# A change to a kernel

A Trainium2 kernel in raw Bass. Each change is traced through the code before it is run; then its result is given, and at the end why.

## The inputs

From the reference program:

~~~python
kernel_name = 'mk_conv_seq_d2_conv_nchw128_r2_a7c1d2'
~~~

The reference program's inputs, by name, type and shape:

~~~text
x: float32 [4, 64, 32, 32]
L0_conv_norm_w: float32 [64]
L0_conv_norm_b: float32 [64]
L0_conv_Wq: float32 [64, 64]
L0_conv_bq: float32 [64]
L0_conv_Wk: float32 [64, 64]
L0_conv_bk: float32 [64]
L0_conv_Wv: float32 [64, 64]
L0_conv_bv: float32 [64]
L0_conv_Wo: float32 [64, 64]
L0_conv_bo: float32 [64]
L1_conv_gamma: float32 [64]
L1_conv_beta: float32 [64]
L1_conv_wq: float32 [64, 64]
L1_conv_bq: float32 [64]
L1_conv_wk: float32 [64, 64]
L1_conv_bk: float32 [64]
L1_conv_wv: float32 [64, 64]
L1_conv_bv: float32 [64]
L1_conv_wo: float32 [64, 64]
L1_conv_bo: float32 [64]
~~~

## The kernel

This version passes the check below.

~~~python
from contextlib import ExitStack
import concourse.bass as bass
from concourse import mybir
ALU = mybir.AluOpType
ACT = mybir.ActivationFunctionType
AX = mybir.AxisListType
F32 = mybir.dt.float32
F32R = mybir.dt.float32r
P = 128
WA, WB, WVO, NORM_W, NORM_B, BIAS_QK, EPS = 0, P, 2 * P, 3 * P, 3 * P + 1, 3 * P + 2, 3 * P + 3
UNIT_COLS = 3 * P + 4
VAL_T, OUT_W, BIAS_O, BIAS_V = UNIT_COLS, UNIT_COLS + P, UNIT_COLS + 2 * P, UNIT_COLS + 2 * P + 1
LAYER_COLS = UNIT_COLS + 2 * P + 2
LAYERS = 2
RING = 3
MAX_LEAD = 3
def attention_pair(nc, x, layer_params, consts, out):
    B, _, HALF = x.shape
    C = P // 2
    N = 2 * HALF
    TILES = N // P
    UNITS = LAYERS * B
    ADDS = TILES - 1
    SCALE = float(C) ** -0.5
    LAST_LOOP = UNITS - 2
    assert LAST_LOOP % RING == 0 and B == RING + 1
    with ExitStack() as ctx:
        def sb(name, shape, dt=F32):
            return ctx.enter_context(nc.sbuf_tensor(name, shape, dt))
        def psum(name, shape):
            return ctx.enter_context(nc.psum_tensor(name, shape, F32))
        def sem(name):
            return ctx.enter_context(nc.semaphore(name))
        xs = sb("xs", [P, ((LAYERS + 1) * B + 1) * HALF])
        layer = [sb(f"layer{n}", [P, LAYER_COLS]) for n in range(LAYERS)]
        cur = layer[0]
        const_sb = sb("const_sb", [P, 2 * P])
        ident, group_mean = const_sb[:, 0:P], const_sb[:, P:2 * P]
        ones = sb("ones", [P, C])
        started = sb("started", [P, 6])
        minus_half = sb("minus_half", [P, 1])
        out_const = sb("out_const", [P, UNITS + 1])
        stats6 = sb("stats6", [P, 6])
        means, sq_devs = stats6[:, 1::3], stats6[:, 2::3]
        mean_sum = sb("mean_sum", [P, 1])
        mean_dev = sb("mean_dev", [P, 2])
        dev_sq = sb("dev_sq", [P, 2])
        var_about = sb("var_about", [P, 2])
        var_eps = sb("var_eps", [P, 1])
        rstd = sb("rstd", [P, 1])
        gain = sb("gain", [P, 1])
        neg_shift = sb("neg_shift", [P, 1])
        h = sb("h", [P, HALF])
        qk_hi = sb("qk_hi", [P, N], F32R)
        qk_lo = sb("qk_lo", [P, N], F32R)
        q_both = [sb(f"q_both{b}", [P, N], F32R) for b in range(RING)]
        k_twice = [sb(f"k_twice{b}", [P, N], F32R) for b in range(RING)]
        q_max = [sb(f"q_max{b}", [P, N], F32R) for b in range(RING)]
        k_low = [sb(f"k_low{b}", [P, N], F32R) for b in range(RING)]
        vals = [sb(f"vals{b}", [P, HALF]) for b in range(RING)]
        neg_max = [sb(f"neg_max{b}", [P, TILES]) for b in range(RING)]
        max_rows = sb("max_rows", [TILES, P], F32R)
        probs = [sb(f"probs{t}", [P, N]) for t in range(TILES)]
        prob_sum = [sb(f"prob_sum{b}", [P, N]) for b in range(RING)]
        attn = sb("attn", [P, HALF])
        den = sb("den", [P, HALF])
        rden = sb("rden", [P, HALF])
        scaled = sb("scaled", [P, HALF])
        ps_scores = [psum(f"ps_scores{b}", [P, N]) for b in range(2)]
        ps_max = psum("ps_max", [P, N])
        ps_attn = psum("ps_attn", [P, HALF])
        ps_misc = psum("ps_misc", [P, HALF])
        x_in = [sem(f"x_in{b}") for b in range(B)]
        params_in = [sem(f"params_in{n}") for n in range(LAYERS)]
        consts_in = sem("consts_in")
        filled = sem("filled")
        setup_mm = sem("setup_mm")
        setup_done = sem("setup_done")
        gn_step = sem("gn_step")
        group_stat = sem("group_stat")
        var_ready = sem("var_ready")
        rstd_ready = sem("rstd_ready")
        h_ready = sem("h_ready")
        qk_ready = sem("qk_ready")
        hi_done = sem("hi_done")
        lo_done = sem("lo_done")
        spread = [sem(f"spread{b}") for b in range(RING)]
        v_ready = sem("v_ready")
        v_copied = sem("v_copied")
        max_mm = sem("max_mm")
        max_done = sem("max_done")
        max_turned = sem("max_turned")
        max_staged = sem("max_staged")
        max_in = [sem(f"max_in{b}") for b in range(RING)]
        scores_ready = sem("scores_ready")
        exp_done = sem("exp_done")
        probs_read = sem("probs_read")
        probs_added = sem("probs_added")
        attn_copied = sem("attn_copied")
        den_ready = sem("den_ready")
        den_copied = sem("den_copied")
        rden_done = sem("rden_done")
        scaled_done = sem("scaled_done")
        final_done = sem("final_done")
        stored = sem("stored")
        low_zero = sem("low_zero")
        layer_switched = sem("layer_switched")
        CHUNKS = 4
        GN = 8
        SPREADS = 12
        def slot(unit):
            return bass.ds((unit + 1) * HALF, HALF)
        def slot_part(unit, part):
            return bass.ds((unit + 1) * HALF + part * (HALF // 2), HALF // 2)
        def halves():
            return (slice(0, HALF), slice(HALF, N))
        block = ctx.enter_context(nc.Block())
        def in_ring(r, i, d):
            return (r + d) % RING, i + (r + d) // RING
        @block.sync
        def _(sp):
            for half in range(2):
                rows = slice(half * C, half * C + C)
                sp.dma_start(xs[rows, HALF:2 * HALF], x[0, rows, :]).then_inc(x_in[0], 16)
            sp.dma_start(const_sb[:, :], consts).then_inc(consts_in, 16)
            for b in range(1, B):
                sp.dma_start(xs[:, (b + 1) * HALF:(b + 2) * HALF], x[b]).then_inc(x_in[b], 16)
            def spread_qk(unit, b, unit_before_done):
                if unit_before_done is not None:
                    sp.wait_ge(scores_ready, unit_before_done)
                for half, cols in enumerate(halves()):
                    sp.wait_ge(hi_done, 2 * unit + half + 1)
                    moves = [(q_both[b][0:C, cols], qk_hi[0:C, cols]), (q_max[b][0:C, cols], qk_hi[0:C, cols]),
                             (k_twice[b][0:C, cols], qk_hi[C:P, cols]), (k_twice[b][C:P, cols], qk_hi[C:P, cols]),
                             (q_both[b][C:P, cols], qk_lo[0:C, cols]), (k_low[b][0:C, cols], qk_lo[C:P, cols])]
                    for n, (dst, src) in enumerate(moves):
                        if n == 4:
                            sp.wait_ge(lo_done, 2 * unit + half + 1)
                        sp.dma_start(dst.bitcast(F32), src.bitcast(F32)).then_inc(spread[b], 16)
            def place_max(unit, b):
                sp.wait_ge(max_staged, unit + 1)
                row = q_max[b][C:C + 1, :].bitcast(F32).rearrange("p (t n) -> p t n", t=TILES)
                sp.dma_start(row, max_rows[:, :].bitcast(F32)).then_inc(max_in[b], 16)
            def window(w, r, prep, nxt):
                if prep:
                    spread_qk(w + 2, (r + 2) % RING, TILES * w + 1)
                if nxt:
                    place_max(w + 1, (r + 1) % RING)
            sp.wait_ge(filled, RING)
            spread_qk(0, 0, None)
            spread_qk(1, 1, None)
            place_max(0, 0)
            with sp.Fori(0, LAST_LOOP // RING) as i:
                for r in range(RING):
                    window(i * RING + r, r, True, True)
            window(UNITS - 2, 0, False, True)
            for image in range(B):
                unit = UNITS - B + image
                sp.wait_ge(final_done, 2 * (unit + 1) + 1)
                s = (unit + B + 1) * HALF
                sp.dma_start(out[image], xs[:, s:s + HALF]).then_inc(stored, 16)
            sp.wait_ge(stored, 16 * B)
        @block.gpsimd
        def _(pool):
            pool.memset(ones[:, :], 1.0).then_inc(probs_added, ADDS)
            pool.wait_ge(probs_added, ADDS)
            pool.memset(minus_half[:, :], -0.5).then_inc(probs_read, TILES)
            pool.wait_ge(probs_read, TILES)
            def root(unit):
                pool.wait_ge(var_ready, unit + 1)
                pool.tensor_tensor(rstd[:, :], var_eps[:, :], minus_half[:, :], ALU.pow).then_inc(rstd_ready, 1)
            def add(w, b, t):
                pool.wait_ge(exp_done, TILES * w + t + 2)
                first = probs[0] if t == 1 else prob_sum[b]
                pool.wait_ge(probs_added, ADDS * (w + 1) + t - 1)
                pool.tensor_tensor(prob_sum[b][:, :], first[:, :], probs[t][:, :], ALU.add).then_inc(probs_added, 1)
            def window(w, r, prep):
                for t in range(1, TILES):
                    add(w, r, t)
                    if t == 1 and prep:
                        root(w + 2)
            root(0)
            root(1)
            with pool.Fori(0, LAST_LOOP // RING) as i:
                for r in range(RING):
                    window(i * RING + r, r, True)
            for w in range(LAST_LOOP, UNITS):
                window(w, w % RING, False)
        @block.scalar
        def _(act):
            for n in range(LAYERS):
                act.dma_start(layer[n][:, :], layer_params[n]).then_inc(params_in[n], 16)
            def qk_high(unit, half, before):
                if half == 0 and before:
                    act.wait_ge(spread[before[0]], 16 * SPREADS * (before[1] + 1))
                act.wait_ge(qk_ready, 2 * unit + half + 1)
                act.activation(qk_hi[:, halves()[half]], ps_misc[:, :], ACT.Identity,
                               bias=cur[:, BIAS_QK:BIAS_QK + 1]).then_inc(hi_done, 1)
            def copy_v(unit, b):
                act.wait_ge(v_ready, unit + 1)
                act.activation(vals[b][:, :], ps_misc[:, :], ACT.Copy).then_inc(v_copied, 1)
            def stage_max(unit, before):
                if before:
                    act.wait_ge(max_in[before[0]], 16 * (before[1] + 1))
                act.wait_ge(max_turned, unit + 1)
                act.activation(max_rows[:, :], ps_misc[0:TILES, 0:P], ACT.Copy).then_inc(max_staged, 1)
            def copy_den(unit):
                act.wait_ge(den_ready, unit + 1)
                act.wait_ge(rden_done, (unit + 1) * CHUNKS + 1)
                act.activation(den[:, :], ps_misc[:, :], ACT.Copy).then_inc(den_copied, 1)
            def exp(unit, t):
                act.wait_ge(scores_ready, TILES * unit + t + 1)
                act.wait_ge(probs_read, TILES * unit + t + 1)
                act.wait_ge(probs_added, ADDS * unit + max(t, 1))
                act.activation(probs[t][:, :], ps_scores[t % 2][:, :], ACT.Exp, scale=SCALE).then_inc(exp_done, 1)
            def copy_attn(unit):
                act.wait_ge(probs_read, TILES * (unit + 2))
                act.wait_ge(final_done, 2 * unit + 1)
                act.activation(attn[:, :], ps_attn[:, :], ACT.Copy).then_inc(attn_copied, 1)
            def window(w, r, i, prep, nxt, more):
                for t in range(TILES):
                    if t + 1 < TILES:
                        exp(w, t + 1)
                    elif more:
                        exp(w + 1, 0)
                    if prep and t == 2:
                        qk_high(w + 2, 0, in_ring(r, i, 1))
                        qk_high(w + 2, 1, None)
                    if prep and t == 3:
                        copy_v(w + 2, (r + 2) % RING)
                    if t == 4:
                        if isinstance(w, int) or r:
                            copy_den(w - 1)
                        else:
                            with act.If(i > 0):
                                copy_den(w - 1)
                    if nxt and t == 5:
                        stage_max(w + 1, in_ring(r, i, 0))
                copy_attn(w)
            for u in range(2):
                qk_high(u, 0, (0, 0) if u else None)
                qk_high(u, 1, None)
                copy_v(u, u)
            stage_max(0, None)
            exp(0, 0)
            with act.Fori(0, LAST_LOOP // RING) as i:
                for r in range(RING):
                    window(i * RING + r, r, i, True, True, True)
            for w in range(LAST_LOOP, UNITS):
                window(w, w % RING, w // RING, False, w + 1 < UNITS, w + 1 < UNITS)
            copy_den(UNITS - 1)
        @block.vector
        def _(dve):
            def gn_stats(unit):
                dve.bn_stats(stats6[:, :], xs[:, slot(unit)]).then_inc(gn_step, 1)
                dve.wait_ge(gn_step, GN * unit + 1)
                dve.tensor_tensor(mean_sum[:, :], means[:, 0:1], means[:, 1:2], ALU.add).then_inc(gn_step, 1)
            def gn_about(unit):
                dve.wait_ge(group_stat, 2 * unit + 1)
                dve.tensor_scalar(mean_dev[:, :], means, ps_misc[:, 0:1], None, ALU.subtract).then_inc(gn_step, 1)
                dve.wait_ge(gn_step, GN * unit + 3)
                dve.tensor_tensor(dev_sq[:, :], mean_dev[:, :], mean_dev[:, :], ALU.mult).then_inc(gn_step, 1)
                dve.wait_ge(gn_step, GN * unit + 4)
                dve.scalar_tensor_tensor(out=var_about[:, :], in0=sq_devs, scalar=2.0 / HALF, in1=dev_sq[:, :],
                                         op0=ALU.mult, op1=ALU.add).then_inc(gn_step, 1)
            def gn_var(unit):
                dve.wait_ge(group_stat, 2 * unit + 2)
                dve.tensor_scalar(var_eps[:, :], ps_misc[:, 1:2], cur[:, EPS:EPS + 1], None, ALU.add).then_inc(var_ready, 1)
            def gn_apply(unit):
                dve.wait_ge(rstd_ready, unit + 1)
                dve.tensor_tensor(gain[:, :], rstd[:, :], cur[:, NORM_W:NORM_W + 1], ALU.mult).then_inc(gn_step, 1)
                dve.wait_ge(gn_step, GN * unit + 6)
                dve.scalar_tensor_tensor(out=neg_shift[:, :], in0=ps_misc[:, 0:1], scalar=gain[:, :],
                                         in1=cur[:, NORM_B:NORM_B + 1], op0=ALU.mult, op1=ALU.subtract).then_inc(gn_step, 1)
                dve.wait_ge(gn_step, GN * unit + 7)
                dve.wait_ge(v_copied, unit)
                dve.tensor_scalar(h[:, :], xs[:, slot(unit)], gain[:, :], neg_shift[:, :],
                                  ALU.mult, ALU.subtract).then_inc(gn_step, 1)
            def qk_low(unit, half):
                cols = halves()[half]
                dve.wait_ge(hi_done, 2 * unit + half + 1)
                dve.scalar_tensor_tensor(out=qk_lo[:, cols], in0=ps_misc[:, :], scalar=cur[:, BIAS_QK:BIAS_QK + 1],
                                         in1=qk_hi[:, cols].bitcast(F32), op0=ALU.add,
                                         op1=ALU.subtract).then_inc(lo_done, 1)
            def row_max(unit, b, t):
                dve.wait_ge(max_mm, TILES * unit + t + 1)
                dve.tensor_reduce(neg_max[b][:, t:t + 1], ps_max[:, :], AX.X, ALU.max, negate=True).then_inc(max_done, 1)
            def reciprocal(unit, chunk):
                cols = slice(chunk * HALF // CHUNKS, (chunk + 1) * HALF // CHUNKS)
                if chunk == 0:
                    dve.wait_ge(den_copied, unit + 2)
                dve.reciprocal(rden[:, cols], den[:, cols]).then_inc(rden_done, 1)
            def final(unit, part):
                cols = slice(part * HALF // 2, (part + 1) * HALF // 2)
                dve.wait_ge(attn_copied, unit + 2)
                dve.wait_ge(rden_done, (unit + 1) * CHUNKS + (part + 1) * CHUNKS // 2 + 1)
                dve.tensor_tensor(scaled[:, cols], attn[:, cols], rden[:, cols], ALU.mult).then_inc(scaled_done, 1)
                dve.wait_ge(scaled_done, 2 * (unit + 1) + part + 1)
                dve.scalar_tensor_tensor(out=xs[:, slot_part(unit + B, part)], in0=scaled[:, cols],
                                         scalar=out_const[:, bass.ds(unit + 1, 1)], in1=xs[:, slot_part(unit, part)],
                                         op0=ALU.add, op1=ALU.add).then_inc(final_done, 1)
            def finish(unit, t):
                if t >= 4:
                    reciprocal(unit, t - 4)
                if t == 6:
                    final(unit, 0)
                if t == 7:
                    final(unit, 1)
            def window(w, r, i, prep, nxt):
                if prep and r == RING - 1:
                    dve.wait_ge(v_copied, w + 2)
                    dve.wait_ge(setup_done, 2 * LAYERS)
                    dve.tensor_copy(cur[:, 0:UNIT_COLS], layer[1][:, 0:UNIT_COLS]).then_inc(layer_switched, 1)
                for t in range(TILES):
                    m = t + MAX_LEAD
                    if prep and t == 0:
                        gn_stats(w + 2)
                    if prep and t == 1:
                        gn_var(w + 2)
                    if m < TILES and nxt:
                        row_max(w + 1, (r + 1) % RING, m)
                    elif m >= TILES and prep:
                        row_max(w + 2, (r + 2) % RING, m - TILES)
                    if prep and t == 0:
                        if r == RING - 1:
                            dve.wait_ge(layer_switched, i + 1)
                        gn_about(w + 2)
                    if prep and t == 1:
                        gn_apply(w + 2)
                    if prep and t == 2:
                        qk_low(w + 2, 0)
                        qk_low(w + 2, 1)
                    if t >= 4:
                        if isinstance(w, int) or r:
                            finish(w - 1, t)
                        else:
                            with dve.If(i > 0):
                                finish(w - 1, t)
                dve.wait_ge(final_done, 2 * w + 1)
            def setup(n):
                dve.wait_ge(setup_mm, n + 1)
                dve.wait_ge(params_in[n], 16)
                for half in range(2):
                    rows = slice(half * C, half * C + C)
                    dve.tensor_copy(layer[n][rows, WVO + half * C:WVO + half * C + C], ps_misc[rows, 0:C])
                dve.tensor_scalar(out_const[:, n * B + 1:(n + 1) * B + 1], ones[:, 0:B], ps_misc[:, C:C + 1],
                                  layer[n][:, BIAS_O:BIAS_O + 1], ALU.mult, ALU.add).then_inc(setup_done, 1)
                dve.memset(layer[n][:, EPS:EPS + 1], (1e-5, 1e-6)[n]).then_inc(setup_done, 1)
            starts = ((exp_done, 1), (attn_copied, 1), (den_copied, 1), (final_done, 1),
                      (rden_done, CHUNKS + 1), (scaled_done, 2))
            for n, (semaphore, value) in enumerate(starts):
                dve.memset(started[:, n:n + 1], 0.0).then_inc(semaphore, value)
            for b in range(RING):
                dve.memset(k_low[b][C:P, :].bitcast(F32), 0.0).then_inc(low_zero, 1)
                dve.memset(q_max[b][C:P, :].bitcast(F32), 0.0).then_inc(low_zero, 1)
            dve.wait_ge(low_zero, 2 * RING)
            for b in range(RING):
                dve.memset(k_low[b][C:C + 1, :].bitcast(F32), 1.0).then_inc(filled, 1)
            dve.wait_ge(probs_added, ADDS)
            setup(0)
            for u in range(2):
                dve.wait_ge(x_in[u], 32 if u == 0 else 16)
                dve.wait_ge(setup_done, 2)
                gn_stats(u)
                gn_about(u)
                gn_var(u)
                gn_apply(u)
                qk_low(u, 0)
                qk_low(u, 1)
            setup(1)
            for t in range(TILES):
                row_max(0, 0, t)
            for t in range(MAX_LEAD):
                row_max(1, 1, t)
            for b in range(2, B):
                dve.wait_ge(x_in[b], 16)
            with dve.Fori(0, LAST_LOOP // RING) as i:
                for r in range(RING):
                    window(i * RING + r, r, i, True, True)
            for w in range(LAST_LOOP, UNITS):
                window(w, w % RING, w // RING, False, w + 1 < UNITS)
            for t in range(4, TILES):
                finish(UNITS - 1, t)
        @block.tensor
        def _(pe):
            def group_mean_of(unit):
                pe.wait_ge(gn_step, GN * unit + 2)
                pe.matmul(ps_misc[:, 0:1], group_mean, mean_sum[:, :], start=True, stop=True).then_inc(group_stat, 1)
            def group_var_of(unit):
                pe.wait_ge(gn_step, GN * unit + 5)
                for parity in range(2):
                    mm = pe.matmul(ps_misc[:, 1:2], group_mean, var_about[:, parity:parity + 1],
                                   start=(parity == 0), stop=(parity == 1))
                mm.then_inc(group_stat, 1)
            def project_qk(unit, half):
                if half == 0:
                    pe.wait_ge(gn_step, GN * unit + 8)
                else:
                    pe.wait_ge(lo_done, 2 * unit + 1)
                w = cur[:, (WA, WB)[half]:(WA, WB)[half] + P]
                pe.matmul(ps_misc[:, :], w, h[:, :], start=True, stop=True).then_inc(qk_ready, 1)
            def project_v(unit):
                pe.wait_ge(lo_done, 2 * unit + 2)
                for j in range(HALF // P):
                    cols = slice(j * P, (j + 1) * P)
                    mm = pe.matmul(ps_misc[:, cols], h[:, cols], cur[:, WVO:WVO + P], start=True, stop=True)
                mm.then_inc(v_ready, 1)
            def max_scores(unit, b, rounds, t):
                if t == 0:
                    pe.wait_ge(spread[b], 16 * SPREADS * (rounds + 1))
                pe.wait_ge(max_done, TILES * unit + t)
                for cols in halves():
                    mm = pe.matmul(ps_max[:, cols], q_both[b][:, t * P:(t + 1) * P], k_twice[b][:, cols],
                                   start=True, stop=True)
                mm.then_inc(max_mm, 1)
            def turn_max(unit, b):
                pe.wait_ge(max_done, TILES * (unit + 1))
                if not (isinstance(unit, int) and unit == 0):
                    pe.wait_ge(v_copied, min(unit + 2, UNITS) if isinstance(unit, int) else unit + 2)
                    pe.wait_ge(den_copied, unit)
                pe.transpose(ps_misc[0:TILES, 0:P], neg_max[b][:, :], ident).then_inc(max_turned, 1)
            def scores(unit, b, rounds, t):
                if t == 0:
                    pe.wait_ge(spread[b], 16 * SPREADS * (rounds + 1))
                    pe.wait_ge(max_in[b], 16 * (rounds + 1))
                if not (isinstance(unit, int) and unit == 0 and t < 2):
                    pe.wait_ge(exp_done, TILES * unit + t)
                keys = slice(t * P, (t + 1) * P)
                ps = ps_scores[t % 2]
                for cols in halves():
                    pe.matmul(ps[:, cols], k_twice[b][:, keys], q_both[b][:, cols], start=True, stop=False)
                for cols in halves():
                    mm = pe.matmul(ps[:, cols], k_low[b][:, keys], q_max[b][:, cols], start=False, stop=True)
                mm.then_inc(scores_ready, 1)
            def values(unit, b, t):
                if t == 0:
                    pe.wait_ge(v_copied, unit + 1)
                    pe.wait_ge(attn_copied, unit + 1)
                pe.wait_ge(exp_done, TILES * unit + t + 2)
                half, j = divmod(t, TILES // 2)
                v = vals[b][:, j * P + half * C:j * P + half * C + C]
                for n, cols in enumerate(halves()):
                    mm = pe.matmul(ps_attn[n * C:(n + 1) * C, :], v, probs[t][:, cols],
                                   start=(t == 0), stop=(t == TILES - 1))
                mm.then_inc(probs_read, 1)
            def denominators(unit, b):
                pe.wait_ge(probs_added, ADDS * (unit + 2))
                pe.wait_ge(v_copied, min(unit + 4, UNITS) if isinstance(unit, int) else unit + 4)
                for n, cols in enumerate(halves()):
                    mm = pe.matmul(ps_misc[n * C:(n + 1) * C, :], ones[:, :], prob_sum[b][:, cols],
                                   start=True, stop=True)
                mm.then_inc(den_ready, 1)
            def window(w, r, i, prep, nxt):
                for t in range(TILES):
                    if t + 1 < TILES:
                        scores(w, *in_ring(r, i, 0), t + 1)
                    elif nxt:
                        scores(w + 1, *in_ring(r, i, 1), 0)
                    if prep and t == 0:
                        pe.wait_ge(max_staged, w + 1)
                        group_mean_of(w + 2)
                    if prep and t == 1:
                        group_var_of(w + 2)
                    if prep and t == 2:
                        project_qk(w + 2, 0)
                    if t == 4:
                        if isinstance(w, int) or r:
                            denominators(w - 1, (r - 1) % RING)
                        else:
                            with pe.If(i > 0):
                                denominators(w - 1, (r - 1) % RING)
                    m = t + MAX_LEAD
                    if m < TILES and nxt:
                        max_scores(w + 1, *in_ring(r, i, 1), m)
                    elif m >= TILES and prep:
                        max_scores(w + 2, *in_ring(r, i, 2), m - TILES)
                    if prep and t == 3:
                        project_v(w + 2)
                    if nxt and t == 5:
                        turn_max(w + 1, (r + 1) % RING)
                    values(w, r, t)
                    if prep and t == 2:
                        project_qk(w + 2, 1)
            def setup(n):
                p = layer[n]
                pe.wait_ge(params_in[n], 16)
                pe.matmul(ps_misc[:, 0:C], p[0:C, VAL_T:VAL_T + P], p[0:C, OUT_W:OUT_W + C], start=True, stop=True)
                pe.matmul(ps_misc[:, C:C + 1], p[0:C, OUT_W:OUT_W + P], p[0:C, BIAS_V:BIAS_V + 1],
                          start=True, stop=True).then_inc(setup_mm, 1)
            pe.wait_ge(consts_in, 16)
            setup(0)
            for u in range(2):
                pe.wait_ge(setup_done, 2)
                if u:
                    pe.wait_ge(v_copied, u)
                group_mean_of(u)
                group_var_of(u)
                project_qk(u, 0)
                project_qk(u, 1)
                project_v(u)
            pe.wait_ge(v_copied, 2)
            setup(1)
            for t in range(TILES):
                max_scores(0, 0, 0, t)
            pe.wait_ge(setup_done, 4)
            turn_max(0, 0)
            for t in range(MAX_LEAD):
                max_scores(1, 1, 0, t)
            scores(0, 0, 0, 0)
            with pe.Fori(0, LAST_LOOP // RING) as i:
                for r in range(RING):
                    window(i * RING + r, r, i, True, True)
            for w in range(LAST_LOOP, UNITS):
                window(w, w % RING, w // RING, False, w + 1 < UNITS)
            pe.wait_ge(den_copied, UNITS)
            denominators(UNITS - 1, (UNITS - 1) % RING)
def pack_layer(np, wq, wk, bq, bk, v_rows, o_cols, bv, bo, norm_w, norm_b):
    C = wq.shape[0]
    p = np.zeros((P, LAYER_COLS), wq.dtype)
    for half, at in enumerate((WA, WB)):
        rows = slice(half * C, half * C + C)
        p[rows, at:at + C] = wq
        p[rows, at + C:at + P] = wk
        p[rows, NORM_W] = norm_w
        p[rows, NORM_B] = norm_b
        p[rows, BIAS_QK] = (bq, bk)[half]
        p[rows, BIAS_O] = bo
        p[0:C, VAL_T + half * C:VAL_T + half * C + C] = v_rows
        p[0:C, OUT_W + half * C:OUT_W + half * C + C] = o_cols
    p[0:C, BIAS_V] = bv
    return p
def kernel(**inputs):
    import numpy as np
    import concourse.bacc as bacc
    from concourse.bass_utils import run_bass_kernel_spmd
    a = {k: np.asarray(v) for k, v in inputs.items()}
    x = a["x"]
    B, C, H, W = x.shape
    half = H * W // 2
    xh = np.ascontiguousarray(x.reshape(B, C, 2, half).transpose(0, 2, 1, 3).reshape(B, 2 * C, half))
    g0 = lambda n: a["L0_conv_" + n]
    g1 = lambda n: a["L1_conv_" + n]
    layers = np.stack([
        pack_layer(np, g0("Wq"), g0("Wk"), g0("bq"), g0("bk"), g0("Wv").T, g0("Wo"), g0("bv"), g0("bo"),
                   g0("norm_w"), g0("norm_b")),
        pack_layer(np, g1("wq").T, g1("wk").T, g1("bq"), g1("bk"), g1("wv"), g1("wo").T, g1("bv"), g1("bo"),
                   g1("gamma"), g1("beta")),
    ])
    per_group = C // 32
    group = np.arange(P) % C // per_group
    consts = np.concatenate([np.eye(P), (group[:, None] == group[None, :]) / (4 * per_group)], 1).astype(np.float32)
    nc = bacc.Bacc("TRN2", target_bir_lowering=False, num_devices=1)
    arrays = {"x_dram": xh, "layers_dram": layers, "consts_dram": consts}
    aps = [nc.dram_tensor(k, v.shape, F32, kind="ExternalInput").ap() for k, v in arrays.items()]
    out = nc.dram_tensor("out_dram", xh.shape, F32, kind="ExternalOutput").ap()
    attention_pair(nc, *aps, out)
    r = run_bass_kernel_spmd(nc, [arrays], core_ids=[0])
    got = r.results[0]["out_dram"]
    return got.reshape(B, 2, C, half).transpose(0, 2, 1, 3).reshape(B, C, H, W)
~~~

## The check

Each version is built for the chip and then run in the instruction-level simulator with its race detector on. The run must end, and the outputs must be finite and agree with the reference within bounds. A version can fail by a data race, a semaphore race, a deadlock, NaN or inf, wrong values, a read of memory that it has not written, or a refusal by the build. The simulator fills memory that was never written with NaN and refuses most reads of bytes that still belong to an earlier tile. The race detector takes semaphore waits and drains, with what follows from them, as order. Queue order serves between TensorE's matmuls and transposes, except in the row-tile case below; on another engine it does not order a compute instruction's write after an earlier compute instruction's read, whatever the distance. It also counts as data races, when nothing orders them, two engines on one PSUM bank and 32-partition quadrant, reads included; two matmuls from different row tiles of one tiling mode into one bank and quadrant; and two Pool instructions in which different Q7 cores both read or both write the same 16 partitions, the cores being counted from each operand's start partition. A wait on an engine's compute instruction covers its earlier compute instructions. Most reads of SBUF or PSUM bytes last written under another tensor's name are refused, padding included.

## Change 1, to the kernel above

~~~diff
--- before.py
+++ after.py
@@ -43,6 +43,7 @@
         stats6 = sb("stats6", [P, 6])
         means, sq_devs = stats6[:, 1::3], stats6[:, 2::3]
         mean_sum = sb("mean_sum", [P, 1])
+        mean = sb("mean", [P, 1])
         mean_dev = sb("mean_dev", [P, 2])
         dev_sq = sb("dev_sq", [P, 2])
         var_about = sb("var_about", [P, 2])
@@ -53,16 +54,17 @@
         h = sb("h", [P, HALF])
         qk_hi = sb("qk_hi", [P, N], F32R)
         qk_lo = sb("qk_lo", [P, N], F32R)
-        q_both = [sb(f"q_both{b}", [P, N], F32R) for b in range(RING)]
+        q_sides = [sb(f"q_sides{b}", [P, 2, N], F32R) for b in range(RING)]
+        q_both = [q_sides[b][:, 0] for b in range(RING)]
+        q_max = [q_sides[b][:, 1] for b in range(RING)]
         k_twice = [sb(f"k_twice{b}", [P, N], F32R) for b in range(RING)]
-        q_max = [sb(f"q_max{b}", [P, N], F32R) for b in range(RING)]
         k_low = [sb(f"k_low{b}", [P, N], F32R) for b in range(RING)]
         vals = [sb(f"vals{b}", [P, HALF]) for b in range(RING)]
         neg_max = [sb(f"neg_max{b}", [P, TILES]) for b in range(RING)]
         max_rows = sb("max_rows", [TILES, P], F32R)
         probs = [sb(f"probs{t}", [P, N]) for t in range(TILES)]
         prob_sum = [sb(f"prob_sum{b}", [P, N]) for b in range(RING)]
-        attn = sb("attn", [P, HALF])
+        attn = [sb(f"attn{b}", [P, HALF]) for b in range(RING)]
         den = sb("den", [P, HALF])
         rden = sb("rden", [P, HALF])
         scaled = sb("scaled", [P, HALF])
@@ -106,8 +108,8 @@
         low_zero = sem("low_zero")
         layer_switched = sem("layer_switched")
         CHUNKS = 4
-        GN = 8
-        SPREADS = 12
+        GN = 9
+        SPREADS = 8
         def slot(unit):
             return bass.ds((unit + 1) * HALF, HALF)
         def slot_part(unit, part):
@@ -129,14 +131,16 @@
                 if unit_before_done is not None:
                     sp.wait_ge(scores_ready, unit_before_done)
                 for half, cols in enumerate(halves()):
+                    q_hi, k_hi = (qk_hi[rows, cols].bitcast(F32) for rows in (slice(0, C), slice(C, P)))
+                    q_lo, k_lo = (qk_lo[rows, cols].bitcast(F32) for rows in (slice(0, C), slice(C, P)))
+                    k_rows = k_twice[b][:, cols].bitcast(F32).rearrange("(twice c) n -> twice c n", twice=2)
                     sp.wait_ge(hi_done, 2 * unit + half + 1)
-                    moves = [(q_both[b][0:C, cols], qk_hi[0:C, cols]), (q_max[b][0:C, cols], qk_hi[0:C, cols]),
-                             (k_twice[b][0:C, cols], qk_hi[C:P, cols]), (k_twice[b][C:P, cols], qk_hi[C:P, cols]),
-                             (q_both[b][C:P, cols], qk_lo[0:C, cols]), (k_low[b][0:C, cols], qk_lo[C:P, cols])]
-                    for n, (dst, src) in enumerate(moves):
-                        if n == 4:
-                            sp.wait_ge(lo_done, 2 * unit + half + 1)
-                        sp.dma_start(dst.bitcast(F32), src.bitcast(F32)).then_inc(spread[b], 16)
+                    sp.dma_start(q_sides[b][0:C, :, cols].bitcast(F32),
+                                 q_hi.unsqueeze(1).broadcast_to([C, 2, HALF])).then_inc(spread[b], 16)
+                    sp.dma_start(k_rows, k_hi.unsqueeze(0).broadcast_to([2, C, HALF])).then_inc(spread[b], 16)
+                    sp.wait_ge(lo_done, 2 * unit + half + 1)
+                    sp.dma_start(q_both[b][C:P, cols].bitcast(F32), q_lo).then_inc(spread[b], 16)
+                    sp.dma_start(k_low[b][0:C, cols].bitcast(F32), k_lo).then_inc(spread[b], 16)
             def place_max(unit, b):
                 sp.wait_ge(max_staged, unit + 1)
                 row = q_max[b][C:C + 1, :].bitcast(F32).rearrange("p (t n) -> p t n", t=TILES)
@@ -213,30 +217,30 @@
                 act.wait_ge(probs_read, TILES * unit + t + 1)
                 act.wait_ge(probs_added, ADDS * unit + max(t, 1))
                 act.activation(probs[t][:, :], ps_scores[t % 2][:, :], ACT.Exp, scale=SCALE).then_inc(exp_done, 1)
-            def copy_attn(unit):
+            def copy_attn(unit, b):
                 act.wait_ge(probs_read, TILES * (unit + 2))
-                act.wait_ge(final_done, 2 * unit + 1)
-                act.activation(attn[:, :], ps_attn[:, :], ACT.Copy).then_inc(attn_copied, 1)
+                act.activation(attn[b][:, :], ps_attn[:, :], ACT.Copy).then_inc(attn_copied, 1)
             def window(w, r, i, prep, nxt, more):
                 for t in range(TILES):
                     if t + 1 < TILES:
                         exp(w, t + 1)
                     elif more:
                         exp(w + 1, 0)
-                    if prep and t == 2:
-                        qk_high(w + 2, 0, in_ring(r, i, 1))
-                        qk_high(w + 2, 1, None)
-                    if prep and t == 3:
-                        copy_v(w + 2, (r + 2) % RING)
-                    if t == 4:
+                    if t == 1:
                         if isinstance(w, int) or r:
                             copy_den(w - 1)
                         else:
                             with act.If(i > 0):
                                 copy_den(w - 1)
+                    if prep and t == 2:
+                        qk_high(w + 2, 0, in_ring(r, i, 1))
+                    if prep and t == 3:
+                        qk_high(w + 2, 1, None)
+                    if prep and t == 4:
+                        copy_v(w + 2, (r + 2) % RING)
                     if nxt and t == 5:
                         stage_max(w + 1, in_ring(r, i, 0))
-                copy_attn(w)
+                copy_attn(w, r)
             for u in range(2):
                 qk_high(u, 0, (0, 0) if u else None)
                 qk_high(u, 1, None)
@@ -260,6 +264,7 @@
                 dve.tensor_scalar(mean_dev[:, :], means, ps_misc[:, 0:1], None, ALU.subtract).then_inc(gn_step, 1)
                 dve.wait_ge(gn_step, GN * unit + 3)
                 dve.tensor_tensor(dev_sq[:, :], mean_dev[:, :], mean_dev[:, :], ALU.mult).then_inc(gn_step, 1)
+                dve.tensor_copy(mean[:, :], ps_misc[:, 0:1]).then_inc(gn_step, 1)
                 dve.wait_ge(gn_step, GN * unit + 4)
                 dve.scalar_tensor_tensor(out=var_about[:, :], in0=sq_devs, scalar=2.0 / HALF, in1=dev_sq[:, :],
                                          op0=ALU.mult, op1=ALU.add).then_inc(gn_step, 1)
@@ -269,10 +274,10 @@
             def gn_apply(unit):
                 dve.wait_ge(rstd_ready, unit + 1)
                 dve.tensor_tensor(gain[:, :], rstd[:, :], cur[:, NORM_W:NORM_W + 1], ALU.mult).then_inc(gn_step, 1)
-                dve.wait_ge(gn_step, GN * unit + 6)
-                dve.scalar_tensor_tensor(out=neg_shift[:, :], in0=ps_misc[:, 0:1], scalar=gain[:, :],
+                dve.wait_ge(gn_step, GN * unit + 7)
+                dve.scalar_tensor_tensor(out=neg_shift[:, :], in0=mean[:, :], scalar=gain[:, :],
                                          in1=cur[:, NORM_B:NORM_B + 1], op0=ALU.mult, op1=ALU.subtract).then_inc(gn_step, 1)
-                dve.wait_ge(gn_step, GN * unit + 7)
+                dve.wait_ge(gn_step, GN * unit + 8)
                 dve.wait_ge(v_copied, unit)
                 dve.tensor_scalar(h[:, :], xs[:, slot(unit)], gain[:, :], neg_shift[:, :],
                                   ALU.mult, ALU.subtract).then_inc(gn_step, 1)
@@ -290,22 +295,22 @@
                 if chunk == 0:
                     dve.wait_ge(den_copied, unit + 2)
                 dve.reciprocal(rden[:, cols], den[:, cols]).then_inc(rden_done, 1)
-            def final(unit, part):
+            def final(unit, b, part):
                 cols = slice(part * HALF // 2, (part + 1) * HALF // 2)
                 dve.wait_ge(attn_copied, unit + 2)
                 dve.wait_ge(rden_done, (unit + 1) * CHUNKS + (part + 1) * CHUNKS // 2 + 1)
-                dve.tensor_tensor(scaled[:, cols], attn[:, cols], rden[:, cols], ALU.mult).then_inc(scaled_done, 1)
+                dve.tensor_tensor(scaled[:, cols], attn[b][:, cols], rden[:, cols], ALU.mult).then_inc(scaled_done, 1)
                 dve.wait_ge(scaled_done, 2 * (unit + 1) + part + 1)
                 dve.scalar_tensor_tensor(out=xs[:, slot_part(unit + B, part)], in0=scaled[:, cols],
                                          scalar=out_const[:, bass.ds(unit + 1, 1)], in1=xs[:, slot_part(unit, part)],
                                          op0=ALU.add, op1=ALU.add).then_inc(final_done, 1)
-            def finish(unit, t):
-                if t >= 4:
-                    reciprocal(unit, t - 4)
+            def finish(unit, b, t):
+                if 2 <= t < 2 + CHUNKS:
+                    reciprocal(unit, t - 2)
+                if t == 4:
+                    final(unit, b, 0)
                 if t == 6:
-                    final(unit, 0)
-                if t == 7:
-                    final(unit, 1)
+                    final(unit, b, 1)
             def window(w, r, i, prep, nxt):
                 if prep and r == RING - 1:
                     dve.wait_ge(v_copied, w + 2)
@@ -317,6 +322,14 @@
                         gn_stats(w + 2)
                     if prep and t == 1:
                         gn_var(w + 2)
+                    if 2 <= t < 7:
+                        if isinstance(w, int) or r:
+                            finish(w - 1, (r - 1) % RING, t)
+                        else:
+                            with dve.If(i > 0):
+                                finish(w - 1, (r - 1) % RING, t)
+                    if prep and t == 3:
+                        qk_low(w + 2, 0)
                     if m < TILES and nxt:
                         row_max(w + 1, (r + 1) % RING, m)
                     elif m >= TILES and prep:
@@ -327,15 +340,8 @@
                         gn_about(w + 2)
                     if prep and t == 1:
                         gn_apply(w + 2)
-                    if prep and t == 2:
-                        qk_low(w + 2, 0)
+                    if prep and t == 3:
                         qk_low(w + 2, 1)
-                    if t >= 4:
-                        if isinstance(w, int) or r:
-                            finish(w - 1, t)
-                        else:
-                            with dve.If(i > 0):
-                                finish(w - 1, t)
                 dve.wait_ge(final_done, 2 * w + 1)
             def setup(n):
                 dve.wait_ge(setup_mm, n + 1)
@@ -379,22 +385,22 @@
                     window(i * RING + r, r, i, True, True)
             for w in range(LAST_LOOP, UNITS):
                 window(w, w % RING, w // RING, False, w + 1 < UNITS)
-            for t in range(4, TILES):
-                finish(UNITS - 1, t)
+            for t in range(2, 7):
+                finish(UNITS - 1, (UNITS - 1) % RING, t)
         @block.tensor
         def _(pe):
             def group_mean_of(unit):
                 pe.wait_ge(gn_step, GN * unit + 2)
                 pe.matmul(ps_misc[:, 0:1], group_mean, mean_sum[:, :], start=True, stop=True).then_inc(group_stat, 1)
             def group_var_of(unit):
-                pe.wait_ge(gn_step, GN * unit + 5)
+                pe.wait_ge(gn_step, GN * unit + 6)
                 for parity in range(2):
                     mm = pe.matmul(ps_misc[:, 1:2], group_mean, var_about[:, parity:parity + 1],
                                    start=(parity == 0), stop=(parity == 1))
                 mm.then_inc(group_stat, 1)
             def project_qk(unit, half):
                 if half == 0:
-                    pe.wait_ge(gn_step, GN * unit + 8)
+                    pe.wait_ge(gn_step, GN * unit + 9)
                 else:
                     pe.wait_ge(lo_done, 2 * unit + 1)
                 w = cur[:, (WA, WB)[half]:(WA, WB)[half] + P]
@@ -445,7 +451,6 @@
                 mm.then_inc(probs_read, 1)
             def denominators(unit, b):
                 pe.wait_ge(probs_added, ADDS * (unit + 2))
-                pe.wait_ge(v_copied, min(unit + 4, UNITS) if isinstance(unit, int) else unit + 4)
                 for n, cols in enumerate(halves()):
                     mm = pe.matmul(ps_misc[n * C:(n + 1) * C, :], ones[:, :], prob_sum[b][:, cols],
                                    start=True, stop=True)
@@ -461,26 +466,32 @@
                         group_mean_of(w + 2)
                     if prep and t == 1:
                         group_var_of(w + 2)
+                    if prep and t == 3:
+                        project_qk(w + 2, 1)
+                    m = t + MAX_LEAD
+                    if m < TILES and nxt:
+                        max_scores(w + 1, *in_ring(r, i, 1), m)
+                    elif m >= TILES and prep:
+                        max_scores(w + 2, *in_ring(r, i, 2), m - TILES)
                     if prep and t == 2:
+                        if r == 0 and not isinstance(w, int):
+                            pe.wait_ge(den_copied, w + 1)
                         project_qk(w + 2, 0)
-                    if t == 4:
+                    if nxt and t == 5:
+                        turn_max(w + 1, (r + 1) % RING)
+                    values(w, r, t)
+                    if t == 1:
+                        if prep:
+                            pe.wait_ge(var_ready, w + 3)
+                        elif w < UNITS:
+                            pe.wait_ge(max_staged, min(w + 1, UNITS))
                         if isinstance(w, int) or r:
                             denominators(w - 1, (r - 1) % RING)
                         else:
                             with pe.If(i > 0):
                                 denominators(w - 1, (r - 1) % RING)
-                    m = t + MAX_LEAD
-                    if m < TILES and nxt:
-                        max_scores(w + 1, *in_ring(r, i, 1), m)
-                    elif m >= TILES and prep:
-                        max_scores(w + 2, *in_ring(r, i, 2), m - TILES)
-                    if prep and t == 3:
+                    if prep and t == 4:
                         project_v(w + 2)
-                    if nxt and t == 5:
-                        turn_max(w + 1, (r + 1) % RING)
-                    values(w, r, t)
-                    if prep and t == 2:
-                        project_qk(w + 2, 1)
             def setup(n):
                 p = layer[n]
                 pe.wait_ge(params_in[n], 16)
~~~

### Trace

1. The hunks, in order.
- New `mean` [P,1].
- `q_both` and `q_max` become views of `q_sides[b]` [P,2,N]; `attn` becomes a ring of three.
- `GN` goes 8→9 and `SPREADS` 12→8.
- `spread_qk` issues four DMAs per half, two with broadcast sources.
- `copy_attn` loses its `final_done` wait.
- ACT: `copy_den(w-1)` moves t=4→t=1, `qk_high` half 1 to t=3, `copy_v` to t=4.
- DVE: a mean copy is added, and `neg_shift` reads `mean`. `finish` runs at t=2..6, and `qk_low` moves to t=3.
- PE: `denominators` moves to the end of t=1 without its `v_copied` wait. `project_qk` half 0 stays at t=2, half 1 moves to t=3, and `project_v` to t=4. A `den_copied` wait is added for r==0.

2. Sizes. TILES=8 matches the t tests, giving N=1024 and HALF=512. The assertion gives B=4, UNITS=8 and LAST_LOOP=6. `ps_misc` is one bank. SBUF growth is 2×2 KiB for `attn` plus a few bytes; `q_sides` replaces equal space.

3. `GN`. The increments per unit are: stats 1, sum 2, mean_dev 3, dev_sq 4, mean copy 5, var_about 6, gain 7, neg_shift 8, h 9. The waits are 1, 2, 3, 4, 6 (variance matmul), 7, 8 and 9 (projection). `wait_ge(gn_step, GN*unit+7)` covers gain and the earlier mean copy. The next write of `mean` follows a wait for `neg_shift` at 8 in the same queue. The count agrees.

4. `SPREADS`. Two halves times four DMAs is 8, so 128 per round. Unit 0 reaches 128, and unit 3 in slot 0 reaches 256 = 16*8*(1+1). Readers wait for those totals. The rows written are `q_both` and `q_max` 0:C, all of `k_twice`, `q_both` C:P and `k_low` 0:C, the same set as before.

5. The DMA operands. `k_rows` is "(twice c) n -> twice c n": dim 0 steps 64 partitions and dim 1 steps one. The Trainium skill's DMA page warns that a non-leading SBUF dim that steps whole partitions builds and runs but mis-addresses on the chip, since the partition comes from dim 0. The source has the same form, with a zero step leading. On silicon, `k_twice` would be mostly unwritten. Whether this simulator applies that rule or flat indexing is not shown by the printed lines, so this remains a real risk of a refusal or an unwritten read. The `q_sides` destination keeps partitions in dim 0 and its free dims inside the row, so it has no such problem.

6. `attn` ring. Can `copy_attn(w)` overwrite data that `final(w-3)` still reads? `copy_den(w-1)` on ACT waits `rden_done >= 4w+1`. The start contributes 5 and reciprocal(u,chunk) gives 4(u+1)+chunk+2, so 4w+1 means reciprocal(w-2,3), which DVE runs in window w-1 at t=5. `final(w-3,1)` ran in window w-2 at t=6, earlier in that queue. The wait covers it. In window 3, r==0, i=1 makes the If taken, so the wait is there too.

7. `denominators(w-1)` at PE t=1 writes all of `ps_misc`. Earlier readers: `stage_max(w)` is covered by `max_staged, w+1` at t=0. `gn_about` and the mean copy precede `gn_var(w+2)` on DVE, covered by `var_ready, w+3`. In windows 6 and 7, `max_staged` 7 and 8 cover the turned rows. `copy_v(w+1)` was covered by `turn_max(w)` or by v-related waits: `turn_max(w)` waits `v_copied >= w+2`, that is `copy_v(w+1)`. The removed `v_copied` wait is made up for here.

8. After `denominators(w-1)`, ACT `copy_den(w-1)` reads `ps_misc` and raises `den_copied` to w+1. The next writer is `project_qk(w+2,0)` at PE t=2. For r=0 the line `pe.wait_ge(den_copied, w + 1)` orders it. What orders it for r=1 and r=2? Window w=1:
- `scores(1,3)` waits `exp_done >= 11`. exp(u,t) yields 8u+t+2, so this is `exp(1,1)`. ACT runs it at t=0, and `copy_den(0)` comes after `exp(1,2)` at t=1.
- `max_scores(2,5)` waits `max_done >= 21`, which is `row_max(2,4)`, on DVE at t=1. The first `den_copied` waiter on DVE is `reciprocal(0,0)` at t=2, later.
- `project_qk(3,0)` waits `gn_step >= 36`, the write of `h` by `gn_apply(3)` at DVE t=1, again before the t=2 reciprocal.
- Behind that write stand `rstd_ready` (Pool `root(3)`, after `add(1,1)`, which needs only `exp(1,1)`) and `v_copied >= 3` (`copy_v(2)`, window 0).
- `turn_max(1)` waited `den_copied >= 1`, the start value. `values(1,2)` stands after the projection and needs only `exp(1,2)`.

9. No chain reaches `den_copied` 2 before the matmul of `project_qk(3,0)`. ACT may therefore still be reading denominators while PE writes the same bank and quadrants. Window 2 repeats it with `copy_den(1)` against `project_qk(4,0)`, and windows 4 and 5 do so likewise. The PSUM page of the Trainium skill says an overlapping TensorE write and ScalarE read in one bank and quadrant is a collision, so the two need a semaphore between them. In simulated time the norm chain may delay the projection past the copy, but that is timing and not an order.

10. Could a stall arise? PE t=3 half 1 waits `lo_done` from DVE t=3, which follows `reciprocal(w-1,1)` and `hi_done` from ACT t=2. ACT's `exp(w,3)` needs `scores(w,3)`, issued before on PE. `copy_den(w-1)` needs `denominators(w-1)`, whose `var_ready` comes from DVE t=1 start. `max_scores(w+2,0)` at t=5 needs spreads that follow the t=3 `qk_low`. No cycle appears. `copy_v` at ACT t=4 follows `project_v` at PE t=4, also free.

11. The two half projections: half 1 waits `lo_done` of half 0, and `qk_low` of half 0 waits `hi_done`. `project_v` waits `lo_done` of half 1. These `ps_misc` reuses are ordered.

12. Weighing. The unordered `ps_misc` write against `copy_den` at r=1 and r=2 is present on every schedule, as the waits are fixed. The partition-stepping DMA pattern would be met earlier, but it depends on simulator or builder behaviour not shown. The forecast is a data race on `ps_misc`, first at w=1.

Verdict before the run: it fails with a data race (chance of passing: 13 in 100).

### Result

The version was refused by the build.

~~~text
AssertionError: Cannot rearrange SBTensorHandle or PSumTensorHandle across different partitions
  line 567, in kernel: attention_pair(nc, *aps, out)
  line 122, in attention_pair: @block.sync
  line 154, in _: spread_qk(0, 0, None)
  line 136, in spread_qk: k_rows = k_twice[b][:, cols].bitcast(F32).rearrange("(twice c) n -> twice c n", twice=2)
~~~

## Trying a fix

Step 5 suspected `k_rows`; the build refuses its partition split at line 136. Each copy in `k_twice` needs its own DMA: five per half, so `SPREADS` is 10. Step 9's separate `ps_misc` fault would show next, so the `den_copied` wait must cover every `r`.

~~~diff
--- before.py
+++ after.py
@@ -110,5 +110,5 @@
         CHUNKS = 4
         GN = 9
-        SPREADS = 8
+        SPREADS = 10
         def slot(unit):
             return bass.ds((unit + 1) * HALF, HALF)
@@ -134,9 +134,9 @@
                     q_hi, k_hi = (qk_hi[rows, cols].bitcast(F32) for rows in (slice(0, C), slice(C, P)))
                     q_lo, k_lo = (qk_lo[rows, cols].bitcast(F32) for rows in (slice(0, C), slice(C, P)))
-                    k_rows = k_twice[b][:, cols].bitcast(F32).rearrange("(twice c) n -> twice c n", twice=2)
                     sp.wait_ge(hi_done, 2 * unit + half + 1)
                     sp.dma_start(q_sides[b][0:C, :, cols].bitcast(F32),
                                  q_hi.unsqueeze(1).broadcast_to([C, 2, HALF])).then_inc(spread[b], 16)
-                    sp.dma_start(k_rows, k_hi.unsqueeze(0).broadcast_to([2, C, HALF])).then_inc(spread[b], 16)
+                    sp.dma_start(k_twice[b][0:C, cols].bitcast(F32), k_hi).then_inc(spread[b], 16)
+                    sp.dma_start(k_twice[b][C:P, cols].bitcast(F32), k_hi).then_inc(spread[b], 16)
                     sp.wait_ge(lo_done, 2 * unit + half + 1)
                     sp.dma_start(q_both[b][C:P, cols].bitcast(F32), q_lo).then_inc(spread[b], 16)
@@ -475,6 +475,5 @@
                         max_scores(w + 2, *in_ring(r, i, 2), m - TILES)
                     if prep and t == 2:
-                        if r == 0 and not isinstance(w, int):
-                            pe.wait_ge(den_copied, w + 1)
+                        pe.wait_ge(den_copied, w + 1)
                         project_qk(w + 2, 0)
                     if nxt and t == 5:
~~~

Every SBUF operand now takes its partitions from dim 0 alone, and ten increments of 16 per unit match the waits for 160 a round. The wider wait needs only `denominators(w - 1)` and `exp(w, 2)`, whose scores PE issued earlier, so it closes no cycle. The broadcast into `q_sides` stays and has not yet been built; that is the main remaining risk. Chance of passing: 80 in 100.

The patched version passed the check.

The run confirms that the patched version builds and passes the check; it was not run on a chip. No hunk ran alone, so the `den_copied` hunk is unproven alone. The patch cures the fault, giving up the merged `k_twice` DMA and any overlap of `project_qk(w + 2, 0)` with `copy_den(w - 1)`. "needs only" is false: `copy_den` also waits for `rden_done`, which DVE raises in window w - 1, so there is still no cycle. The same wait before `gn_apply` writes `h` would also serve.

## Why change 1 failed

The deciding rule is the builder's own: a view of an `SBTensorHandle` or `PSumTensorHandle` may not be rearranged across partitions. The DMA page's warning of a pattern that "builds and runs" but mis-addresses is met too late here. Before the change, each move named one partition slice on either side.

The second fault's rule is that two engines on one PSUM bank and quadrant need an order. Formerly `turn_max`, the next `ps_misc` writer after `denominators`, waited for `den_copied`.

On a chip. The build refuses this version, so no program exists and nothing reaches a chip.

The trace in hindsight. Step 5 quoted the right pattern, named the rule on dim 0 and mentioned "a refusal or an unwritten read". It then left the outcome open. Step 12 ranked the line below the race because it "depends on simulator or builder behaviour not shown". Building precedes every run, and the split of the partition axis stood in print. The exact assertion was not printed before the run, and the DMA page has such a pattern build; but a refusal or an unwritten read would each come before the race. The forecast in step 12 and the verdict, a data race, are false: the build stopped first. In step 8, "needs only" leaves out that `add(1,1)` also waits for `probs_added`, raised by earlier Pool instructions; this adds no order after `copy_den(0)`.

The race of steps 8 and 9 holds on recount for r = 1 and 2. No run reported it: the build stopped first, and the patched version lacks the fault, since its `pe.wait_ge(den_copied, w + 1)` applies for every r.

To carry over. When a change rearranges a view of an SBUF or PSUM tensor, check first whether the pattern splits or moves the partition axis. A suspected refusal by the builder is met before any race in the same version.
